# A change to a kernel

A Trainium2 kernel in raw Bass for eight cores. Each change is traced through the code before it is run; then its result is given, and at the end why.

## The inputs

From the reference program:

~~~python
kernel_name = 'mk_seq_postln_d1_jaxref_4096_18357c'
def setup_inputs(seed: int = 0):
    np.random.seed(seed)
    _w = jnp.asarray
    def _L0_attn_setup():
        import jax, jax.numpy as jnp
        import numpy as np
        NUM_HEADS = 32
        NUM_KV_HEADS = 8
        HEAD_DIM = 128
        HIDDEN = 4096
        BLOCK_SIZE = 16
        NUM_BLOCKS = 512
        BLOCKS_PER_REQ = 256
        B, S = (1, 2048)
        ROPE_BASE = 10000.0
        def _rope_cos_sin(seq_len, dim, dtype):
            inv_freq = 1.0 / ROPE_BASE ** (jnp.arange(0, dim, 2, dtype=jnp.float32) / dim)
            t = jnp.arange(seq_len, dtype=jnp.float32)
            freqs = jnp.outer(t, inv_freq)
            emb = jnp.concatenate([freqs, freqs], -1)
            return (jnp.cos(emb).astype(dtype), jnp.sin(emb).astype(dtype))
        def _rotate_half(x):
            d = x.shape[-1] // 2
            return jnp.concatenate([-x[..., d:], x[..., :d]], axis=-1)
        key = jax.random.key(seed)
        ks = jax.random.split(key, 6)
        sc = 0.02
        return {'hidden_states': jax.random.normal(ks[0], (B, S, HIDDEN), jnp.float32), 'k_cache': jax.random.normal(ks[1], (NUM_BLOCKS, NUM_KV_HEADS, BLOCK_SIZE, HEAD_DIM), jnp.float32), 'v_cache': jax.random.normal(ks[2], (NUM_BLOCKS, NUM_KV_HEADS, BLOCK_SIZE, HEAD_DIM), jnp.float32), 'Wq': jax.random.normal(ks[3], (HIDDEN, HIDDEN), jnp.float32) * sc, 'Wo': jax.random.normal(ks[4], (HIDDEN, HIDDEN), jnp.float32) * sc, 'block_table': jax.random.randint(ks[5], (BLOCKS_PER_REQ,), 0, NUM_BLOCKS, jnp.int32)}
    _L0_attn_in = _L0_attn_setup()
    def _L0_ffn_setup():
        import jax, jax.numpy as jnp
        import numpy as np
        UNITS = 4096
        INPUT_SIZE = 4096
        COMPRESSED = INPUT_SIZE * UNITS // 8
        key = jax.random.key(seed)
        k1, k2 = jax.random.split(key)
        x = jax.random.normal(k1, (2, 4096, INPUT_SIZE), dtype=jnp.float32)
        kernel = jax.random.randint(k2, (COMPRESSED,), -1, 2, dtype=jnp.int32).astype(jnp.int8)
        return {'x': x, 'kernel': kernel}
    _L0_ffn_in = _L0_ffn_setup()
    _d = {
        "L0_attn_hidden_states": _L0_attn_in["hidden_states"],
        "L0_attn_k_cache": _L0_attn_in["k_cache"],
        "L0_attn_v_cache": _L0_attn_in["v_cache"],
        "L0_attn_Wq": _L0_attn_in["Wq"],
        "L0_attn_Wo": _L0_attn_in["Wo"],
        "L0_attn_block_table": _L0_attn_in["block_table"],
        "L0_ffn_kernel": _L0_ffn_in["kernel"],
    }
    _x0 = _d["L0_attn_hidden_states"]
    _d["L0_attn_hidden_states"] = jax.random.normal(jax.random.fold_in(jax.random.key(seed), 1), (4, 4096, 4096), dtype=_x0.dtype)
    del _x0
    return _d
~~~

## The kernel

This version passes the check below.

~~~python
import contextlib
import numpy as np
import ml_dtypes
import concourse.bass as bass
import concourse.mybir as mybir
from concourse.bass import IndirectOffsetOnAxis
from concourse.bass_utils import run_bass_kernel_spmd
F32 = mybir.dt.float32
BF16 = mybir.dt.bfloat16
I32 = mybir.dt.int32
I8 = mybir.dt.int8
AF = mybir.ActivationFunctionType
ALU = mybir.AluOpType
NCORES = 8
T = 2048
D = 4096
G = 4
TG = T // G
NRT = TG // 128
NH = 32
HD = 128
NKV = 8
NBLK, BS, NSEL = 512, 16, 256
SCALE = float(np.float32(1.0) / np.float32(np.sqrt(np.float32(128.0))))
CSHIFT = 10.0
EPS = 1e-5
SEQ = 4096
NPAIR = 2 * NKV
NU = 32
_NC_CACHE = None
def _host_tables(core):
    inv_freq = (np.float32(1.0) /
                np.power(np.float32(10000.0),
                         np.arange(0, HD, 2, dtype=np.float32) / np.float32(HD)))
    t = np.arange(SEQ, dtype=np.float32)
    freqs = np.outer(t, inv_freq).astype(np.float32)
    emb = np.concatenate([freqs, freqs], -1)
    cos = np.cos(emb).astype(np.float32)
    sin = np.sin(emb).astype(np.float32)
    off = (core % 2) * T
    return (np.ascontiguousarray(cos[off:off + T].T).astype(ml_dtypes.bfloat16),
            np.ascontiguousarray(sin[off:off + T].T).astype(ml_dtypes.bfloat16))
def _prot():
    p = np.zeros((128, 128), dtype=np.float32)
    for s in range(64):
        p[s, s + 64] = 1.0
    for s in range(64, 128):
        p[s, s - 64] = -1.0
    return p.astype(ml_dtypes.bfloat16)
class _Mem:
    pass
SEMS = (
    "d_const", "d_gather", "d_gstore", "d_vr", "d_x0", "d_x", "d_wq", "d_wo",
    "d_wt0", "d_wt1", "d_wt2", "d_wt3", "d_wtst",
    "d_cs", "d_xt", "d_js0", "d_js1", "d_kv0", "d_kv1", "d_col0", "d_col1",
    "d_z", "d_row", "d_x1b", "d_fk",
    "p_q", "p_rot", "p_s", "p_ctx", "p_sum", "p_bc", "p_o", "p_f",
    "a_q", "a_e", "a_bc", "a_std",
    "v_mul", "v_qt", "v_acc", "v_ctx", "v_rec", "v_nrm", "v_o", "v_ln", "v_var", "v_row",
    "v_f",
    "g_acc",
)
def sync_program(e, m):
    e.dma_start(out=m.onec[:, :], in_=m.ones_col).then_inc(m.d_const, 16)
    e.dma_start(out=m.oner[:, :], in_=m.ones_row).then_inc(m.d_const, 16)
    e.dma_start(out=m.prot[:, :], in_=m.prot_c).then_inc(m.d_const, 16)
    e.dma_start(out=m.konst[:, :], in_=m.konst_c).then_inc(m.d_const, 16)
    e.dma_start(out=m.idx[:, :], in_=m.bt_in.rearrange("(b p) -> p b", p=128),
                allow_slow_non_contiguous=True).then_inc(m.d_const, 16)
    slab_g3 = m.slab[:, :].rearrange("p (h rd) -> p h rd", rd=BS * HD)
    n = 0
    for dst in (m.kg, m.vgo):
        for b in range(2):
            n += 1
            e.wait_ge(m.d_gather, 16 * n)
            e.dma_start(
                out=dst[:, b * 128:(b + 1) * 128, :, :].rearrange("h i r d -> i h (r d)"),
                in_=slab_g3).then_inc(m.d_gstore, 16)
    e.wait_ge(m.d_gstore, 64)
    for hk in range(NKV):
        e.dma_start(out=m.vg[hk, :, :, :],
                    in_=m.vgo[hk, :, :, :].rearrange("(c a) r d -> (a r) c d", a=8)
                    ).then_inc(m.d_vr, 16)
    def build_wT(w16, wTs, obw, first):
        def store(dc):
            s = dc % 4
            e.wait_ge(m.d_wt[s], 16 * ((first + dc) // 4 + 1))
            e.dma_start(out=wTs[:, :, dc, :].rearrange("ob p o -> p ob o"),
                        in_=m.slab[:, s * 4096:(s + 1) * 4096].rearrange(
                            "p (ob o) -> p ob o", o=obw)).then_inc(m.d_wtst, 16)
        for dc in range(32):
            s = dc % 4
            if dc >= 4:
                e.wait_ge(m.d_wtst, 16 * (first + dc - 1))
            e.dma_start(out=m.slab[:, s * 4096:(s + 1) * 4096],
                        in_=w16[:, dc * 128:(dc + 1) * 128], transpose=True
                        ).then_inc(m.d_wt[s], 16)
            if dc >= 1:
                store(dc - 1)
        store(31)
    e.wait_ge(m.d_wq, 64)
    build_wT(m.wq16, m.wqTs, 128, 0)
    for g in range(G):
        if g:
            e.wait_ge(m.v_row, 4 * g)
        e.dma_start(out=m.cosg[:, :], in_=m.cos_in[:, g * TG:(g + 1) * TG]
                    ).then_inc(m.d_cs, 16)
        e.dma_start(out=m.sing[:, :], in_=m.sin_in[:, g * TG:(g + 1) * TG]
                    ).then_inc(m.d_cs, 16)
        if g == 0:
            e.wait_ge(m.d_x0, 16)
        else:
            e.wait_ge(m.d_x, 48)
        for dc in range(32):
            e.dma_start(out=m.xcar[:, dc * TG:(dc + 1) * TG],
                        in_=m.x16[g * TG:(g + 1) * TG, dc * 128:(dc + 1) * 128],
                        transpose=True).then_inc(m.d_xt, 16)
        for jblk in range(NH):
            par = jblk % 2
            if g == 0 and jblk == 0:
                e.wait_ge(m.d_wtst, 16 * 32)
            if jblk >= 2:
                e.wait_ge(m.p_q, g * NH + jblk - 1)
            e.dma_start(out=m.slab[:, par * 4096:(par + 1) * 4096].rearrange(
                            "p (dc j) -> p dc j", j=128),
                        in_=m.wqTs[jblk, :, :, :]).then_inc(m.d_js[par], 16)
        for hk in range(NKV):
            par = hk % 2
            base = par * 8192
            if hk >= 2:
                e.wait_ge(m.p_sum, g * NPAIR + 2 * (hk - 1))
            elif g == 0 and hk == 0:
                e.wait_ge(m.d_vr, 16 * NKV)
            e.dma_start(out=m.kvw[:, base:base + 4096],
                        in_=m.kg[hk, :, :, :].rearrange("i r d -> (i r) d"),
                        transpose=True).then_inc(m.d_kv[par], 16)
            e.dma_start(out=m.kvw[:, base + 4096:base + 8192],
                        in_=m.vg[hk, :, :, :].rearrange("p c d -> p (c d)")
                        ).then_inc(m.d_kv[par], 16)
        if g == 0:
            e.wait_ge(m.d_wo, 64)
            e.wait_ge(m.p_sum, NPAIR)
            build_wT(m.wo16, m.woTs, 256, 32)
        for oblk in range(16):
            par = oblk % 2
            if oblk < 2:
                e.wait_ge(m.p_q, (g + 1) * NH)
                e.wait_ge(m.d_wtst, 16 * 64)
            else:
                e.wait_ge(m.p_o, g * 64 + (oblk - 1) * NRT)
            e.dma_start(out=m.slab[:, par * 8192:(par + 1) * 8192].rearrange(
                            "p (c o) -> p c o", o=256),
                        in_=m.woTs[oblk, :, :, :]).then_inc(m.d_col[par], 16)
        for rt in range(NRT):
            k = g * NRT + rt
            rows = slice(g * TG + rt * 128, g * TG + (rt + 1) * 128)
            if rt == 0:
                e.wait_ge(m.v_o, (g + 1) * 64)
            else:
                e.wait_ge(m.d_row, 16 * k)
                e.wait_ge(m.d_x1b, 16 * k)
            e.dma_start(out=m.z[:, :], in_=m.x_in[rows, :]).then_inc(m.d_z, 16)
            e.wait_ge(m.v_row, k + 1)
            e.dma_start(out=m.x1f[rows, :], in_=m.z[:, :]).then_inc(m.d_row, 16)
    e.wait_ge(m.d_x1b, 16 * 16)
    e.wait_ge(m.d_row, 16 * 16)
    for g in range(G):
        if g:
            e.wait_ge(m.p_f, g * NRT * 2)
        for ic in range(32):
            e.dma_start(out=m.xcar[:, ic * TG:(ic + 1) * TG],
                        in_=m.x1b[g * TG:(g + 1) * TG, ic * 128:(ic + 1) * 128],
                        transpose=True).then_inc(m.d_xt, 16)
        for rt in range(NRT):
            k = g * NRT + rt
            rows = slice(g * TG + rt * 128, g * TG + (rt + 1) * 128)
            e.wait_ge(m.d_row, 16 * (16 + k))
            e.dma_start(out=m.z[:, :], in_=m.x1f[rows, :]).then_inc(m.d_z, 16)
            e.wait_ge(m.v_row, 16 + k + 1)
            e.dma_start(out=m.y_out[rows, :], in_=m.z[:, :]).then_inc(m.d_row, 16)
    e.wait_ge(m.d_const, 16 * 5)
    e.wait_ge(m.d_x, 16 * 3)
    e.wait_ge(m.d_wq, 16 * 4)
    e.wait_ge(m.d_wo, 16 * 4)
    e.wait_ge(m.d_cs, 16 * 2 * G)
    e.wait_ge(m.d_xt, 16 * 32 * 2 * G)
    e.wait_ge(m.d_x1b, 16 * 16)
    e.wait_ge(m.d_fk, 16 * 4)
    e.wait_ge(m.d_row, 16 * 32)
def gpsimd_program(e, m):
    e.dma_start(out=m.x16[0:TG, :], in_=m.x_in[0:TG, :]).then_inc(m.d_x0, 16)
    for i in range(4):
        e.dma_start(out=m.wq16[i * 1024:(i + 1) * 1024, :],
                    in_=m.wq_in[i * 1024:(i + 1) * 1024, :]).then_inc(m.d_wq, 16)
    for i in range(1, G):
        e.dma_start(out=m.x16[i * TG:(i + 1) * TG, :], in_=m.x_in[i * TG:(i + 1) * TG, :]
                    ).then_inc(m.d_x, 16)
    e.wait_ge(m.d_const, 16 * 5)
    n = 0
    for src in (m.kc_in, m.vc_in):
        for b in range(2):
            if n:
                e.wait_ge(m.d_gstore, 16 * n)
            n += 1
            e.indirect_dma_start(m.slab[:, :], None,
                                 src.rearrange("b h r d -> b (h r d)"),
                                 IndirectOffsetOnAxis(m.idx[:, b:b + 1], 0)
                                 ).then_inc(m.d_gather, 16)
    e.wait_ge(m.d_wq, 64)
    for i in range(4):
        e.dma_start(out=m.wo16[i * 1024:(i + 1) * 1024, :],
                    in_=m.wo_in[i * 1024:(i + 1) * 1024, :]).then_inc(m.d_wo, 16)
    for g in range(G):
        for pr in range(NPAIR):
            n = g * NPAIR + pr
            for j in range(3, NU, 4):
                u = n * NU + j
                eb = m.ebuf[:, 3 * 1024:4 * 1024]
                e.wait_ge(m.a_e, u + 1)
                if j == 3:
                    if n:
                        e.wait_ge(m.p_sum, n)
                    e.tensor_copy(m.accg[:, :], eb).then_inc(m.g_acc, 1)
                else:
                    e.wait_ge(m.g_acc, u // 4)
                    e.tensor_add(m.accg[:, :], m.accg[:, :], eb).then_inc(m.g_acc, 1)
        for rt in range(NRT):
            rows = slice(g * TG + rt * 128, g * TG + (rt + 1) * 128)
            e.wait_ge(m.v_row, g * NRT + rt + 1)
            e.dma_start(out=m.x1b[rows, :], in_=m.z[:, :]).then_inc(m.d_x1b, 16)
    for c in range(4):
        e.dma_start(out=m.kvw[:, c * 4096:(c + 1) * 4096],
                    in_=m.fk_in[c * 128:(c + 1) * 128, :]).then_inc(m.d_fk, 16)
def tensor_program(e, m):
    PA = m.PA
    def broadcast_sums(n):
        e.wait_ge(m.v_rec, n)
        e.matmul(PA[:, 3072:3584], m.oner[:, :], m.recip[0:1, 0:512], start=True, stop=True)
        e.matmul(PA[:, 3584:4096], m.oner[:, :], m.recip[0:1, 512:1024], start=True,
                 stop=True).then_inc(m.p_bc, 1)
    for g in range(G):
        if g:
            e.wait_ge(m.v_row, 4 * g)
        else:
            e.wait_ge(m.d_const, 16 * 5)
        e.wait_ge(m.d_xt, 16 * 32 * (g + 1))
        for jblk in range(NH):
            q = g * NH + jblk
            par = jblk % 2
            js = m.slab[:, par * 4096:(par + 1) * 4096]
            qp = PA[:, par * TG:(par + 1) * TG]
            e.wait_ge(m.d_js[par], 16 * (q // 2 + 1))
            if jblk >= 2:
                e.wait_ge(m.a_q, q - 1)
            for dc in range(31):
                e.matmul(qp, js[:, dc * 128:(dc + 1) * 128], m.xcar[:, dc * TG:(dc + 1) * TG],
                         start=(dc == 0), stop=False)
            e.matmul(qp, js[:, 31 * 128:32 * 128], m.xcar[:, 31 * TG:32 * TG],
                     start=False, stop=True).then_inc(m.p_q, 1)
            e.wait_ge(m.a_q, q + 1)
            if jblk >= 2:
                e.wait_ge(m.v_mul, q - 1)
            e.matmul(PA[:, 2048 + par * TG:2048 + (par + 1) * TG], m.prot[:, :],
                     m.qraw[:, par * TG:(par + 1) * TG], start=True, stop=True
                     ).then_inc(m.p_rot, 1)
        e.wait_ge(m.v_qt, (g + 1) * NH)
        for pr in range(NPAIR):
            n = g * NPAIR + pr
            hk = pr // 2
            h0 = 2 * pr
            kbase = (hk % 2) * 8192
            if pr % 2 == 0:
                e.wait_ge(m.d_kv[hk % 2], 32 * (g * 4 + hk // 2 + 1))
            def scores(j):
                u = n * NU + j
                kchunk = m.kvw[:, kbase + j * 128:kbase + (j + 1) * 128]
                s0 = (j % 2) * 1024
                if u >= 2:
                    e.wait_ge(m.a_e, u - 1)
                e.matmul(PA[:, s0:s0 + TG], kchunk, m.qTar[:, h0 * TG:(h0 + 1) * TG],
                         start=True, stop=True)
                e.matmul(PA[:, s0 + TG:s0 + 2 * TG], kchunk,
                         m.qTar[:, (h0 + 1) * TG:(h0 + 2) * TG], start=True, stop=True
                         ).then_inc(m.p_s, 1)
            scores(0)
            for j in range(NU):
                u = n * NU + j
                if j + 1 < NU:
                    scores(j + 1)
                if j == 4 and pr:
                    broadcast_sums(n)
                eb = m.ebuf[:, (j % 4) * 1024:(j % 4 + 1) * 1024]
                vchunk = m.kvw[:, kbase + 4096 + j * 128:kbase + 4096 + (j + 1) * 128]
                e.wait_ge(m.a_e, u + 1)
                if j == 0 and n:
                    e.wait_ge(m.v_ctx, n)
                e.matmul(PA[:, 2048:2048 + TG], vchunk, eb[:, 0:TG], start=(j == 0),
                         stop=(j == 31))
                e.matmul(PA[:, 2048 + TG:2048 + 2 * TG], vchunk, eb[:, TG:2 * TG],
                         start=(j == 0), stop=(j == 31)).then_inc(m.p_ctx, 1)
            e.wait_ge(m.v_acc, 24 * (n + 1))
            e.wait_ge(m.g_acc, 8 * (n + 1))
            if n:
                e.wait_ge(m.a_bc, n)
            for half in range(2):
                o = half * 512
                tail = PA[0:1, 3072 + o:3072 + o + 512]
                e.matmul(tail, m.onec[:, :], m.acc[:, o:o + 512], start=True, stop=False)
                e.matmul(tail, m.onec[:, :], m.acc[:, 1024 + o:1024 + o + 512], start=False,
                         stop=False)
                if half == 0:
                    e.matmul(tail, m.onec[:, :], m.accg[:, o:o + 512], start=False, stop=True)
                else:
                    e.matmul(tail, m.onec[:, :], m.accg[:, o:o + 512], start=False, stop=True
                             ).then_inc(m.p_sum, 1)
        broadcast_sums((g + 1) * NPAIR)
        e.wait_ge(m.v_nrm, (g + 1) * NPAIR)
        for oblk in range(16):
            par = oblk % 2
            e.wait_ge(m.d_col[par], 16 * (g * 8 + oblk // 2 + 1))
            for rt in range(NRT):
                t = g * 64 + oblk * NRT + rt
                slot = t % 8
                pt = PA[:, slot * 512:slot * 512 + 256]
                if oblk * NRT + rt >= 8:
                    e.wait_ge(m.v_o, t - 7)
                for c in range(31):
                    e.matmul(pt, m.xcar[:, c * TG + rt * 128:c * TG + (rt + 1) * 128],
                             m.slab[:, par * 8192 + c * 256:par * 8192 + (c + 1) * 256],
                             start=(c == 0), stop=False)
                e.matmul(pt, m.xcar[:, 31 * TG + rt * 128:31 * TG + (rt + 1) * 128],
                         m.slab[:, par * 8192 + 31 * 256:par * 8192 + 32 * 256],
                         start=False, stop=True).then_inc(m.p_o, 1)
    e.wait_ge(m.v_row, 16)
    e.wait_ge(m.d_fk, 16 * 4)
    for g in range(G):
        e.wait_ge(m.d_xt, 16 * 32 * (G + g + 1))
        for rt in range(NRT):
            for half in range(2):
                k = (g * NRT + rt) * 2 + half
                pb = half * 2048
                if k >= 2:
                    e.wait_ge(m.v_f, k - 1)
                for ic in range(32):
                    for nn in range(4):
                        mm = e.matmul(
                            PA[:, pb + nn * 512:pb + (nn + 1) * 512],
                            m.xcar[:, ic * TG + rt * 128:ic * TG + (rt + 1) * 128],
                            m.kvw[:, (ic % 4) * 4096 + pb + nn * 512:
                                  (ic % 4) * 4096 + pb + (nn + 1) * 512],
                            start=(ic == 0), stop=(ic == 31))
                mm.then_inc(m.p_f, 1)
def scalar_program(e, m):
    PA = m.PA
    def copy_broadcast(n):
        e.wait_ge(m.p_bc, n)
        e.copy(m.z[:, 0:1024], PA[:, 3072:4096]).then_inc(m.a_bc, 1)
    def deviation(k):
        e.wait_ge(m.v_var, k + 1)
        e.activation(m.stdv[:, :], m.varv[:, :], AF.Sqrt, m.konst[:, 1:2], 1.0 / D
                     ).then_inc(m.a_std, 1)
    e.wait_ge(m.d_const, 16 * 5)
    for g in range(G):
        for jblk in range(NH):
            q = g * NH + jblk
            par = jblk % 2
            e.wait_ge(m.p_q, q + 1)
            if jblk >= 2:
                e.wait_ge(m.p_rot, q - 1)
                e.wait_ge(m.v_mul, q - 1)
            e.copy(m.qraw[:, par * TG:(par + 1) * TG], PA[:, par * TG:(par + 1) * TG]
                   ).then_inc(m.a_q, 1)
        if g:
            e.wait_ge(m.d_x1b, 16 * 4 * g)
            e.wait_ge(m.d_row, 16 * 4 * g)
        e.wait_ge(m.v_qt, (g + 1) * NH)
        for pr in range(NPAIR):
            n = g * NPAIR + pr
            for j in range(NU):
                u = n * NU + j
                if j == 4 and pr:
                    copy_broadcast(n)
                e.wait_ge(m.p_s, u + 1)
                if u >= 4:
                    e.wait_ge(m.p_ctx, u - 3)
                    if j % 4 == 3:
                        e.wait_ge(m.g_acc, u // 4)
                    else:
                        e.wait_ge(m.v_acc, 3 * (u // 4 - 1) + j % 4 + 1)
                s0 = (j % 2) * 1024
                e.activation(m.ebuf[:, (j % 4) * 1024:(j % 4 + 1) * 1024],
                             PA[:, s0:s0 + 1024], AF.Exp, m.konst[:, 0:1], SCALE
                             ).then_inc(m.a_e, 1)
        copy_broadcast((g + 1) * NPAIR)
        for rt in range(NRT):
            deviation(g * NRT + rt)
    for k in range(16, 32):
        deviation(k)
def vector_program(e, m):
    PA = m.PA
    ln = 0
    def normalize(n):
        h0 = 2 * ((n - 1) % NPAIR)
        e.wait_ge(m.p_sum, n)
        e.reciprocal(m.recip[:, :], PA[0:1, 3072:4096]).then_inc(m.v_rec, 1)
        e.wait_ge(m.a_bc, n)
        e.wait_ge(m.v_ctx, n)
        e.tensor_mul(m.xcar[:, h0 * TG:(h0 + 1) * TG], m.xcar[:, h0 * TG:(h0 + 1) * TG],
                     m.z[:, 0:TG])
        e.tensor_mul(m.xcar[:, (h0 + 1) * TG:(h0 + 2) * TG],
                     m.xcar[:, (h0 + 1) * TG:(h0 + 2) * TG], m.z[:, TG:2 * TG]
                     ).then_inc(m.v_nrm, 1)
    def layer_norm(k, junk):
        nonlocal ln
        e.wait_ge(m.v_ln, ln)
        e.tensor_scalar_mul(m.mean[:, :], m.mean[:, :], 1.0 / D).then_inc(m.v_ln, 1)
        ln += 1
        e.wait_ge(m.v_ln, ln)
        e.tensor_scalar(m.z[:, :], m.z[:, :], m.mean[:, 0:1], None, op0=ALU.subtract
                        ).then_inc(m.v_ln, 1)
        ln += 1
        e.wait_ge(m.v_ln, ln)
        e.scalar_tensor_tensor(junk, m.z[:, :], 1.0, m.z[:, :], ALU.mult, ALU.mult,
                               accum_out=m.varv[:, :]).then_inc(m.v_var, 1)
        e.wait_ge(m.a_std, k + 1)
        e.reciprocal(m.rstd[:, :], m.stdv[:, :]).then_inc(m.v_ln, 1)
        ln += 1
        e.wait_ge(m.v_ln, ln)
        e.tensor_scalar(m.z[:, :], m.z[:, :], m.rstd[:, 0:1], None, op0=ALU.mult
                        ).then_inc(m.v_row, 1)
    for g in range(G):
        if g:
            e.wait_ge(m.d_x1b, 16 * 4 * g)
            e.wait_ge(m.d_row, 16 * 4 * g)
        e.wait_ge(m.d_cs, 32 * (g + 1))
        for jblk in range(NH):
            q = g * NH + jblk
            par = jblk % 2
            rp = PA[:, 2048 + par * TG:2048 + (par + 1) * TG]
            t0 = m.z[:, par * TG:(par + 1) * TG]
            t1 = m.z[:, 1024 + par * TG:1024 + (par + 1) * TG]
            e.wait_ge(m.p_rot, q + 1)
            if q >= 2:
                e.wait_ge(m.v_qt, q - 1)
            e.tensor_mul(t1, rp, m.sing[:, :])
            e.wait_ge(m.a_q, q + 1)
            e.tensor_mul(t0, m.qraw[:, par * TG:(par + 1) * TG], m.cosg[:, :]
                         ).then_inc(m.v_mul, 1)
            e.wait_ge(m.v_mul, q + 1)
            e.tensor_add(m.qTar[:, jblk * TG:(jblk + 1) * TG], t0, t1).then_inc(m.v_qt, 1)
        for pr in range(NPAIR):
            n = g * NPAIR + pr
            h0 = 2 * pr
            for j in range(NU):
                if j == 4 and pr:
                    normalize(n)
                if j % 4 == 3:
                    continue
                u = n * NU + j
                v = 3 * (u // 4) + j % 4
                eb = m.ebuf[:, (j % 4) * 1024:(j % 4 + 1) * 1024]
                acc = m.acc[:, 1024:2048] if j % 4 == 1 else m.acc[:, 0:1024]
                e.wait_ge(m.a_e, u + 1)
                if j < 2:
                    if n:
                        e.wait_ge(m.p_sum, n)
                    e.tensor_copy(acc, eb).then_inc(m.v_acc, 1)
                else:
                    e.wait_ge(m.v_acc, {0: v, 1: v - 2, 2: v - 1}[j % 4])
                    e.tensor_add(acc, acc, eb).then_inc(m.v_acc, 1)
            e.wait_ge(m.p_ctx, NU * (n + 1))
            if pr:
                e.wait_ge(m.v_nrm, n)
            e.tensor_copy(m.xcar[:, h0 * TG:(h0 + 1) * TG], PA[:, 2048:2048 + TG])
            e.tensor_copy(m.xcar[:, (h0 + 1) * TG:(h0 + 2) * TG],
                          PA[:, 2048 + TG:2048 + 2 * TG]).then_inc(m.v_ctx, 1)
        normalize((g + 1) * NPAIR)
        for t in range(64):
            oblk, rt = t // NRT, t % NRT
            k = g * 64 + t
            slot = k % 8
            e.wait_ge(m.p_o, k + 1)
            e.tensor_copy(m.attnb[:, rt * D + oblk * 256:rt * D + (oblk + 1) * 256],
                          PA[:, slot * 512:slot * 512 + 256]).then_inc(m.v_o, 1)
        e.wait_ge(m.v_o, (g + 1) * 64)
        for rt in range(NRT):
            k = g * NRT + rt
            e.wait_ge(m.d_z, 16 * (k + 1))
            e.scalar_tensor_tensor(m.z[:, :], m.z[:, :], 1.0, m.attnb[:, rt * D:(rt + 1) * D],
                                   ALU.mult, ALU.add, accum_out=m.mean[:, :]
                                   ).then_inc(m.v_ln, 1)
            ln += 1
            layer_norm(k, m.attnb[:, rt * D:(rt + 1) * D])
    for k in range(16):
        e.wait_ge(m.d_z, 16 * (16 + k + 1))
        for half in range(2):
            pb = half * 2048
            e.wait_ge(m.p_f, 2 * k + half + 1)
            e.scalar_tensor_tensor(m.z[:, pb:pb + 2048], m.z[:, pb:pb + 2048], 1.0,
                                   PA[:, pb:pb + 2048], ALU.mult, ALU.add,
                                   accum_out=(m.mean, m.var2)[half][:, :]
                                   ).then_inc(m.v_f, 1)
        e.wait_ge(m.v_f, 2 * k + 2)
        e.tensor_add(m.mean[:, :], m.mean[:, :], m.var2[:, :]).then_inc(m.v_ln, 1)
        ln += 1
        layer_norm(16 + k, m.attnb[:, 0:D])
def build_nc():
    nc = bass.Bass("TRN2", target_bir_lowering=False)
    m = _Mem()
    def dram(name, shape, dtype, kind="Internal"):
        return nc.dram_tensor(name, shape, dtype, kind=kind).ap()
    m.x_in = dram("x_in", [T, D], F32, "ExternalInput")
    m.wq_in = dram("wq_in", [D, D], F32, "ExternalInput")
    m.wo_in = dram("wo_in", [D, D], F32, "ExternalInput")
    m.kc_in = dram("kc_in", [NBLK, NKV, BS, HD], F32, "ExternalInput")
    m.vc_in = dram("vc_in", [NBLK, NKV, BS, HD], F32, "ExternalInput")
    m.bt_in = dram("bt_in", [NSEL], I32, "ExternalInput")
    m.fk_in = dram("fk_in", [512, D], I8, "ExternalInput")
    m.cos_in = dram("cos_in", [HD, T], BF16, "ExternalInput")
    m.sin_in = dram("sin_in", [HD, T], BF16, "ExternalInput")
    m.y_out = dram("y_out", [T, D], F32, "ExternalOutput")
    m.x16 = dram("x16_s", [T, D], BF16)
    m.wq16 = dram("wq16_s", [D, D], BF16)
    m.wo16 = dram("wo16_s", [D, D], BF16)
    m.wqTs = dram("wqT_s", [32, 128, 32, 128], BF16)
    m.woTs = dram("woT_s", [16, 128, 32, 256], BF16)
    m.kg = dram("kg_s", [NKV, NSEL, BS, HD], BF16)
    m.vgo = dram("vgo_s", [NKV, NSEL, BS, HD], BF16)
    m.vg = dram("vg_s", [NKV, 128, 32, HD], BF16)
    m.x1f = dram("x1f_s", [T, D], F32)
    m.x1b = dram("x1b_s", [T, D], BF16)
    m.ones_col = nc.inline_tensor(np.ones((128, 1), dtype=np.float32), name="ones_col").ap()
    m.ones_row = nc.inline_tensor(np.ones((1, 128), dtype=np.float32), name="ones_row").ap()
    m.prot_c = nc.inline_tensor(_prot(), name="prot_c").ap()
    m.konst_c = nc.inline_tensor(
        np.tile(np.array([[-CSHIFT, EPS, 0.0, 0.0]], dtype=np.float32), (128, 1)),
        name="konst_c").ap()
    sbt = nc.alloc_sbuf_tensor
    m.qTar = sbt("qTar", [128, NH * TG], BF16)
    m.xcar = sbt("xcar", [128, 32 * TG], BF16)
    m.kvw = sbt("kvw", [128, 16384], BF16)
    m.slab = sbt("slab", [128, 16384], BF16)
    m.ebuf = sbt("ebuf", [128, 4 * 1024], BF16)
    m.acc = sbt("acc", [128, 2 * 1024], F32)
    m.accg = sbt("accg", [128, 1024], F32)
    m.attnb = sbt("attnb", [128, NRT * D], BF16)
    m.z = sbt("z", [128, D], F32)
    m.qraw = sbt("qraw", [128, 2 * TG], BF16)
    m.cosg = sbt("cosg", [128, TG], BF16)
    m.sing = sbt("sing", [128, TG], BF16)
    m.idx = sbt("idx", [128, 2], I32)
    m.onec = sbt("onec", [128, 1], F32)
    m.oner = sbt("oner", [1, 128], F32)
    m.prot = sbt("prot", [128, 128], BF16)
    m.konst = sbt("konst", [128, 4], F32)
    m.recip = sbt("recip", [1, 1024], F32)
    m.mean = sbt("mean", [128, 1], F32)
    m.var2 = sbt("var2", [128, 1], F32)
    m.varv = sbt("varv", [128, 1], F32)
    m.stdv = sbt("stdv", [128, 1], F32)
    m.rstd = sbt("rstd", [128, 1], F32)
    m.PA = nc.alloc_psum_tensor("PA", [128, 4096], F32)
    with contextlib.ExitStack() as es:
        s = {name: es.enter_context(nc.semaphore(name)) for name in SEMS}
        m.d_const, m.d_gather, m.d_gstore, m.d_vr = (
            s["d_const"], s["d_gather"], s["d_gstore"], s["d_vr"])
        m.d_x0, m.d_x, m.d_wq, m.d_wo = s["d_x0"], s["d_x"], s["d_wq"], s["d_wo"]
        m.d_wt = [s["d_wt0"], s["d_wt1"], s["d_wt2"], s["d_wt3"]]
        m.d_wtst, m.d_cs, m.d_xt = s["d_wtst"], s["d_cs"], s["d_xt"]
        m.d_js = [s["d_js0"], s["d_js1"]]
        m.d_kv = [s["d_kv0"], s["d_kv1"]]
        m.d_col = [s["d_col0"], s["d_col1"]]
        m.d_z, m.d_row, m.d_x1b, m.d_fk = s["d_z"], s["d_row"], s["d_x1b"], s["d_fk"]
        m.p_q, m.p_rot, m.p_s, m.p_ctx = s["p_q"], s["p_rot"], s["p_s"], s["p_ctx"]
        m.p_sum, m.p_bc, m.p_o, m.p_f = s["p_sum"], s["p_bc"], s["p_o"], s["p_f"]
        m.a_q, m.a_e, m.a_bc, m.a_std = s["a_q"], s["a_e"], s["a_bc"], s["a_std"]
        m.v_mul, m.v_qt, m.v_acc, m.v_ctx = s["v_mul"], s["v_qt"], s["v_acc"], s["v_ctx"]
        m.v_rec, m.v_nrm, m.v_o, m.v_ln = s["v_rec"], s["v_nrm"], s["v_o"], s["v_ln"]
        m.v_var, m.v_row, m.v_f, m.g_acc = s["v_var"], s["v_row"], s["v_f"], s["g_acc"]
        with nc.Block() as block:
            @block.sync
            def _(e):
                sync_program(e, m)
            @block.gpsimd
            def _(e):
                gpsimd_program(e, m)
            @block.tensor
            def _(e):
                tensor_program(e, m)
            @block.vector
            def _(e):
                vector_program(e, m)
            @block.scalar
            def _(e):
                scalar_program(e, m)
    return nc
def _get_nc():
    global _NC_CACHE
    if _NC_CACHE is None:
        _NC_CACHE = build_nc()
    return _NC_CACHE
def kernel(L0_attn_hidden_states, L0_attn_k_cache, L0_attn_v_cache,
           L0_attn_Wq, L0_attn_Wo, L0_attn_block_table, L0_ffn_kernel):
    x = np.ascontiguousarray(np.asarray(L0_attn_hidden_states, dtype=np.float32)
                             .reshape(16384, D))
    wq = np.ascontiguousarray(np.asarray(L0_attn_Wq, dtype=np.float32))
    wo = np.ascontiguousarray(np.asarray(L0_attn_Wo, dtype=np.float32))
    kc = np.ascontiguousarray(np.asarray(L0_attn_k_cache, dtype=np.float32))
    vc = np.ascontiguousarray(np.asarray(L0_attn_v_cache, dtype=np.float32))
    bt = np.ascontiguousarray(np.asarray(L0_attn_block_table, dtype=np.int32))
    fk = np.ascontiguousarray(np.asarray(L0_ffn_kernel, dtype=np.int8).reshape(512, D))
    nc = _get_nc()
    in_maps = []
    for c in range(NCORES):
        cosT, sinT = _host_tables(c)
        in_maps.append({
            "x_in": np.ascontiguousarray(x[c * T:(c + 1) * T]),
            "wq_in": wq, "wo_in": wo, "kc_in": kc, "vc_in": vc,
            "bt_in": bt, "fk_in": fk,
            "cos_in": cosT, "sin_in": sinT,
        })
    res = run_bass_kernel_spmd(nc, in_maps, core_ids=list(range(NCORES)))
    out = np.concatenate([np.asarray(r["y_out"]) for r in res.results], axis=0)
    return out.reshape(4, 4096, 4096)
if __name__ == "__main__":
    build_nc()
    print("build ok")
~~~

## The check

Each version is built for the chip and then run in the instruction-level simulator with its race detector on. The run must end, and the outputs must be finite and agree with the reference within bounds. A version can fail by a data race, a semaphore race, a deadlock, NaN or inf, wrong values, a read of memory that it has not written, or a refusal by the build. The simulator fills memory that was never written with NaN and refuses most reads of bytes that still belong to an earlier tile.

## Change 1, to the kernel above

~~~diff
--- before.py
+++ after.py
@@ -47,17 +47,28 @@
     for s in range(64, 128):
         p[s, s - 64] = -1.0
     return p.astype(ml_dtypes.bfloat16)
+def _x_item(g, i):
+    return i if g == 0 else 76 + 12 * (g - 1) + i
+def _wq_item(j):
+    return 4 + j
+def _k_item(g, hk):
+    return 36 + 5 * hk if g == 0 else 80 + 12 * (g - 1) + hk
+def _wo_item(j):
+    return 36 + 5 * (j // 4) + 1 + j % 4
+_K_ITEMS = frozenset(_k_item(g, hk) for g in range(G) for hk in range(NKV))
+def _rows_staged(k):
+    return sum(1 for i in range(k % 4, k + 1, 4) if i not in _K_ITEMS)
 class _Mem:
     pass
 SEMS = (
-    "d_const", "d_gather", "d_gstore", "d_vr", "d_x0", "d_x", "d_wq", "d_wo",
-    "d_wt0", "d_wt1", "d_wt2", "d_wt3", "d_wtst",
+    "d_const", "d_stg0", "d_stg1", "d_stg2", "d_stg3", "d_tr0", "d_tr1", "d_tr2", "d_tr3",
+    "d_kst0", "d_kst1", "d_wtst",
     "d_cs", "d_xt", "d_js0", "d_js1", "d_kv0", "d_kv1", "d_col0", "d_col1",
     "d_z", "d_row", "d_x1b", "d_fk",
     "p_q", "p_rot", "p_s", "p_ctx", "p_sum", "p_bc", "p_o", "p_f",
     "a_q", "a_e", "a_bc", "a_std",
     "v_mul", "v_qt", "v_acc", "v_ctx", "v_rec", "v_nrm", "v_o", "v_ln", "v_var", "v_row",
-    "v_f",
+    "v_f", "v_idx",
     "g_acc",
 )
 def sync_program(e, m):
@@ -67,39 +78,27 @@
     e.dma_start(out=m.konst[:, :], in_=m.konst_c).then_inc(m.d_const, 16)
     e.dma_start(out=m.idx[:, :], in_=m.bt_in.rearrange("(b p) -> p b", p=128),
                 allow_slow_non_contiguous=True).then_inc(m.d_const, 16)
-    slab_g3 = m.slab[:, :].rearrange("p (h rd) -> p h rd", rd=BS * HD)
-    n = 0
-    for dst in (m.kg, m.vgo):
-        for b in range(2):
-            n += 1
-            e.wait_ge(m.d_gather, 16 * n)
-            e.dma_start(
-                out=dst[:, b * 128:(b + 1) * 128, :, :].rearrange("h i r d -> i h (r d)"),
-                in_=slab_g3).then_inc(m.d_gstore, 16)
-    e.wait_ge(m.d_gstore, 64)
-    for hk in range(NKV):
-        e.dma_start(out=m.vg[hk, :, :, :],
-                    in_=m.vgo[hk, :, :, :].rearrange("(c a) r d -> (a r) c d", a=8)
-                    ).then_inc(m.d_vr, 16)
-    def build_wT(w16, wTs, obw, first):
-        def store(dc):
-            s = dc % 4
-            e.wait_ge(m.d_wt[s], 16 * ((first + dc) // 4 + 1))
-            e.dma_start(out=wTs[:, :, dc, :].rearrange("ob p o -> p ob o"),
-                        in_=m.slab[:, s * 4096:(s + 1) * 4096].rearrange(
-                            "p (ob o) -> p ob o", o=obw)).then_inc(m.d_wtst, 16)
-        for dc in range(32):
-            s = dc % 4
-            if dc >= 4:
-                e.wait_ge(m.d_wtst, 16 * (first + dc - 1))
-            e.dma_start(out=m.slab[:, s * 4096:(s + 1) * 4096],
-                        in_=w16[:, dc * 128:(dc + 1) * 128], transpose=True
-                        ).then_inc(m.d_wt[s], 16)
-            if dc >= 1:
-                store(dc - 1)
-        store(31)
-    e.wait_ge(m.d_wq, 64)
-    build_wT(m.wq16, m.wqTs, 128, 0)
+    def quarter(k):
+        return m.attnb[:, (k % 4) * 4096:(k % 4 + 1) * 4096]
+    def store_wq(j):
+        k = _wq_item(j)
+        e.wait_ge(m.d_tr[k % 4], 16 * (k // 4 + 1))
+        e.dma_start(out=m.wqTs[j, :, :, :].rearrange("p c j -> p (c j)"),
+                    in_=m.slab[:, (j % 2) * 4096:(j % 2 + 1) * 4096]).then_inc(m.d_wtst, 16)
+    def store_wo(j):
+        k = _wo_item(j)
+        e.wait_ge(m.d_tr[k % 4], 16 * (k // 4 + 1))
+        e.dma_start(out=m.woTs[j, :, :, :].rearrange("p c o -> p (c o)"),
+                    in_=m.slab[:, (j % 4) * 4096:(j % 4 + 1) * 4096]).then_inc(m.d_wtst, 16)
+    def load_k(g, hk):
+        k = _k_item(g, hk)
+        n = g * NKV + hk
+        base = (hk % 2) * 8192
+        e.wait_ge(m.d_kst[n % 2], 32 * (n // 2 + 1))
+        if n >= 2:
+            e.wait_ge(m.p_sum, 2 * (n - 1))
+        e.dma_start(out=m.kvw[:, base:base + 4096].rearrange("p (c q) -> p c q", q=128),
+                    in_=quarter(k), transpose=True).then_inc(m.d_tr[k % 4], 16)
     for g in range(G):
         if g:
             e.wait_ge(m.v_row, 4 * g)
@@ -107,40 +106,51 @@
                     ).then_inc(m.d_cs, 16)
         e.dma_start(out=m.sing[:, :], in_=m.sin_in[:, g * TG:(g + 1) * TG]
                     ).then_inc(m.d_cs, 16)
-        if g == 0:
-            e.wait_ge(m.d_x0, 16)
-        else:
-            e.wait_ge(m.d_x, 48)
-        for dc in range(32):
-            e.dma_start(out=m.xcar[:, dc * TG:(dc + 1) * TG],
-                        in_=m.x16[g * TG:(g + 1) * TG, dc * 128:(dc + 1) * 128],
-                        transpose=True).then_inc(m.d_xt, 16)
+        for i in range(NRT):
+            k = _x_item(g, i)
+            e.wait_ge(m.d_stg[k % 4], 16 * _rows_staged(k))
+            e.dma_start(out=m.xcar[:, :].rearrange("p (c t) -> p c t", t=TG)[
+                            :, :, i * 128:(i + 1) * 128],
+                        in_=quarter(k), transpose=True).then_inc(m.d_tr[k % 4], 16)
         for jblk in range(NH):
             par = jblk % 2
-            if g == 0 and jblk == 0:
-                e.wait_ge(m.d_wtst, 16 * 32)
+            js = m.slab[:, par * 4096:(par + 1) * 4096]
             if jblk >= 2:
                 e.wait_ge(m.p_q, g * NH + jblk - 1)
-            e.dma_start(out=m.slab[:, par * 4096:(par + 1) * 4096].rearrange(
-                            "p (dc j) -> p dc j", j=128),
-                        in_=m.wqTs[jblk, :, :, :]).then_inc(m.d_js[par], 16)
+            if g == 0:
+                k = _wq_item(jblk)
+                e.wait_ge(m.d_stg[k % 4], 16 * _rows_staged(k))
+                if jblk >= 2:
+                    e.wait_ge(m.d_wtst, 16 * (jblk - 1))
+                e.dma_start(out=js.rearrange("p (dc j) -> p dc j", j=128), in_=quarter(k),
+                            transpose=True).then_inc(m.d_tr[k % 4], 16)
+                if jblk:
+                    store_wq(jblk - 1)
+            else:
+                e.dma_start(out=js.rearrange("p (dc j) -> p dc j", j=128),
+                            in_=m.wqTs[jblk, :, :, :]).then_inc(m.d_js[par], 16)
+        if g == 0:
+            store_wq(NH - 1)
+        load_k(g, 0)
         for hk in range(NKV):
-            par = hk % 2
-            base = par * 8192
-            if hk >= 2:
-                e.wait_ge(m.p_sum, g * NPAIR + 2 * (hk - 1))
-            elif g == 0 and hk == 0:
-                e.wait_ge(m.d_vr, 16 * NKV)
-            e.dma_start(out=m.kvw[:, base:base + 4096],
-                        in_=m.kg[hk, :, :, :].rearrange("i r d -> (i r) d"),
-                        transpose=True).then_inc(m.d_kv[par], 16)
-            e.dma_start(out=m.kvw[:, base + 4096:base + 8192],
-                        in_=m.vg[hk, :, :, :].rearrange("p c d -> p (c d)")
-                        ).then_inc(m.d_kv[par], 16)
+            if hk + 1 < NKV:
+                load_k(g, hk + 1)
+            if g == 0:
+                for j in range(4 * hk, 4 * hk + 4):
+                    k = _wo_item(j)
+                    e.wait_ge(m.d_stg[k % 4], 16 * _rows_staged(k))
+                    if j < 2:
+                        e.wait_ge(m.p_q, NH)
+                        e.wait_ge(m.d_wtst, 16 * NH)
+                    elif j >= 4:
+                        e.wait_ge(m.d_wtst, 16 * (NH + j - 3))
+                    e.dma_start(out=m.slab[:, (j % 4) * 4096:(j % 4 + 1) * 4096].rearrange(
+                                    "p (c o) -> p c o", o=128),
+                                in_=quarter(k), transpose=True).then_inc(m.d_tr[k % 4], 16)
+                    if j:
+                        store_wo(j - 1)
         if g == 0:
-            e.wait_ge(m.d_wo, 64)
-            e.wait_ge(m.p_sum, NPAIR)
-            build_wT(m.wo16, m.woTs, 256, 32)
+            store_wo(31)
         for oblk in range(16):
             par = oblk % 2
             if oblk < 2:
@@ -148,9 +158,10 @@
                 e.wait_ge(m.d_wtst, 16 * 64)
             else:
                 e.wait_ge(m.p_o, g * 64 + (oblk - 1) * NRT)
-            e.dma_start(out=m.slab[:, par * 8192:(par + 1) * 8192].rearrange(
-                            "p (c o) -> p c o", o=256),
-                        in_=m.woTs[oblk, :, :, :]).then_inc(m.d_col[par], 16)
+            for h in range(2):
+                e.dma_start(out=m.slab[:, par * 8192 + h * 4096:par * 8192 + (h + 1) * 4096],
+                            in_=m.woTs[2 * oblk + h, :, :, :].rearrange("p c o -> p (c o)")
+                            ).then_inc(m.d_col[par], 16)
         for rt in range(NRT):
             k = g * NRT + rt
             rows = slice(g * TG + rt * 128, g * TG + (rt + 1) * 128)
@@ -179,41 +190,56 @@
             e.wait_ge(m.v_row, 16 + k + 1)
             e.dma_start(out=m.y_out[rows, :], in_=m.z[:, :]).then_inc(m.d_row, 16)
     e.wait_ge(m.d_const, 16 * 5)
-    e.wait_ge(m.d_x, 16 * 3)
-    e.wait_ge(m.d_wq, 16 * 4)
-    e.wait_ge(m.d_wo, 16 * 4)
     e.wait_ge(m.d_cs, 16 * 2 * G)
-    e.wait_ge(m.d_xt, 16 * 32 * 2 * G)
+    e.wait_ge(m.d_xt, 16 * 32 * G)
     e.wait_ge(m.d_x1b, 16 * 16)
     e.wait_ge(m.d_fk, 16 * 4)
     e.wait_ge(m.d_row, 16 * 32)
 def gpsimd_program(e, m):
-    e.dma_start(out=m.x16[0:TG, :], in_=m.x_in[0:TG, :]).then_inc(m.d_x0, 16)
-    for i in range(4):
-        e.dma_start(out=m.wq16[i * 1024:(i + 1) * 1024, :],
-                    in_=m.wq_in[i * 1024:(i + 1) * 1024, :]).then_inc(m.d_wq, 16)
-    for i in range(1, G):
-        e.dma_start(out=m.x16[i * TG:(i + 1) * TG, :], in_=m.x_in[i * TG:(i + 1) * TG, :]
-                    ).then_inc(m.d_x, 16)
-    e.wait_ge(m.d_const, 16 * 5)
-    n = 0
-    for src in (m.kc_in, m.vc_in):
+    def stage(k, src):
+        if k >= 4:
+            e.wait_ge(m.d_tr[k % 4], 16 * (k // 4))
+        e.dma_start(out=m.attnb[:, (k % 4) * 4096:(k % 4 + 1) * 4096], in_=src
+                    ).then_inc(m.d_stg[k % 4], 16)
+    def gather_kv(g, hk):
+        k = _k_item(g, hk)
+        n = g * NKV + hk
+        base = (hk % 2) * 8192 + 4096
+        e.wait_ge(m.d_tr[k % 4], 16 * (k // 4))
         for b in range(2):
-            if n:
-                e.wait_ge(m.d_gstore, 16 * n)
-            n += 1
-            e.indirect_dma_start(m.slab[:, :], None,
-                                 src.rearrange("b h r d -> b (h r d)"),
-                                 IndirectOffsetOnAxis(m.idx[:, b:b + 1], 0)
-                                 ).then_inc(m.d_gather, 16)
-    e.wait_ge(m.d_wq, 64)
-    for i in range(4):
-        e.dma_start(out=m.wo16[i * 1024:(i + 1) * 1024, :],
-                    in_=m.wo_in[i * 1024:(i + 1) * 1024, :]).then_inc(m.d_wo, 16)
+            o = (k % 4) * 4096 + b * 2048
+            e.indirect_dma_start(m.attnb[:, o:o + 2048], None,
+                                 m.kc_in.rearrange("b h r d -> (b h) (r d)"),
+                                 IndirectOffsetOnAxis(m.idxh[:, b * 8 + hk:b * 8 + hk + 1], 0)
+                                 ).then_inc(m.d_kst[n % 2], 16)
+        for b in range(2):
+            o = base + b * 2048
+            e.indirect_dma_start(m.kvw[:, o:o + 2048], None,
+                                 m.vc_in.rearrange("b h r d -> (b h) (r d)"),
+                                 IndirectOffsetOnAxis(m.idxh[:, b * 8 + hk:b * 8 + hk + 1], 0)
+                                 ).then_inc(m.d_kv[n % 2], 16)
     for g in range(G):
+        if g:
+            e.wait_ge(m.v_row, 4 * g)
+            e.wait_ge(m.d_x1b, 16 * 4 * g)
+        for i in range(NRT):
+            stage(_x_item(g, i), m.x_in[g * TG + i * 128:g * TG + (i + 1) * 128, :])
+        if g == 0:
+            for j in range(NH):
+                stage(_wq_item(j), m.wq_in[j * 128:(j + 1) * 128, :])
+            e.wait_ge(m.v_idx, 16)
+        gather_kv(g, 0)
         for pr in range(NPAIR):
             n = g * NPAIR + pr
+            if pr == 0:
+                gather_kv(g, 1)
             for j in range(3, NU, 4):
+                if j == 7 and pr % 2 == 0:
+                    if 0 < pr < NPAIR - 2:
+                        gather_kv(g, pr // 2 + 1)
+                    if g == 0:
+                        for w in range(2 * pr, 2 * pr + 4):
+                            stage(_wo_item(w), m.wo_in[w * 128:(w + 1) * 128, :])
                 u = n * NU + j
                 eb = m.ebuf[:, 3 * 1024:4 * 1024]
                 e.wait_ge(m.a_e, u + 1)
@@ -243,13 +269,19 @@
             e.wait_ge(m.v_row, 4 * g)
         else:
             e.wait_ge(m.d_const, 16 * 5)
-        e.wait_ge(m.d_xt, 16 * 32 * (g + 1))
+        for i in range(NRT):
+            k = _x_item(g, i)
+            e.wait_ge(m.d_tr[k % 4], 16 * (k // 4 + 1))
         for jblk in range(NH):
             q = g * NH + jblk
             par = jblk % 2
             js = m.slab[:, par * 4096:(par + 1) * 4096]
             qp = PA[:, par * TG:(par + 1) * TG]
-            e.wait_ge(m.d_js[par], 16 * (q // 2 + 1))
+            if g == 0:
+                k = _wq_item(jblk)
+                e.wait_ge(m.d_tr[k % 4], 16 * (k // 4 + 1))
+            else:
+                e.wait_ge(m.d_js[par], 16 * (q // 2 - 15))
             if jblk >= 2:
                 e.wait_ge(m.a_q, q - 1)
             for dc in range(31):
@@ -270,6 +302,8 @@
             h0 = 2 * pr
             kbase = (hk % 2) * 8192
             if pr % 2 == 0:
+                k = _k_item(g, hk)
+                e.wait_ge(m.d_tr[k % 4], 16 * (k // 4 + 1))
                 e.wait_ge(m.d_kv[hk % 2], 32 * (g * 4 + hk // 2 + 1))
             def scores(j):
                 u = n * NU + j
@@ -317,7 +351,8 @@
         e.wait_ge(m.v_nrm, (g + 1) * NPAIR)
         for oblk in range(16):
             par = oblk % 2
-            e.wait_ge(m.d_col[par], 16 * (g * 8 + oblk // 2 + 1))
+            cs = m.slab[:, par * 8192:(par + 1) * 8192].rearrange("p (h c o) -> p c h o", h=2, o=128)
+            e.wait_ge(m.d_col[par], 32 * (g * 8 + oblk // 2 + 1))
             for rt in range(NRT):
                 t = g * 64 + oblk * NRT + rt
                 slot = t % 8
@@ -326,15 +361,15 @@
                     e.wait_ge(m.v_o, t - 7)
                 for c in range(31):
                     e.matmul(pt, m.xcar[:, c * TG + rt * 128:c * TG + (rt + 1) * 128],
-                             m.slab[:, par * 8192 + c * 256:par * 8192 + (c + 1) * 256],
+                             cs[:, c, :, :],
                              start=(c == 0), stop=False)
                 e.matmul(pt, m.xcar[:, 31 * TG + rt * 128:31 * TG + (rt + 1) * 128],
-                         m.slab[:, par * 8192 + 31 * 256:par * 8192 + 32 * 256],
+                         cs[:, 31, :, :],
                          start=False, stop=True).then_inc(m.p_o, 1)
     e.wait_ge(m.v_row, 16)
     e.wait_ge(m.d_fk, 16 * 4)
     for g in range(G):
-        e.wait_ge(m.d_xt, 16 * 32 * (G + g + 1))
+        e.wait_ge(m.d_xt, 16 * 32 * (g + 1))
         for rt in range(NRT):
             for half in range(2):
                 k = (g * NRT + rt) * 2 + half
@@ -428,6 +463,11 @@
         e.wait_ge(m.v_ln, ln)
         e.tensor_scalar(m.z[:, :], m.z[:, :], m.rstd[:, 0:1], None, op0=ALU.mult
                         ).then_inc(m.v_row, 1)
+    e.wait_ge(m.d_const, 16 * 5)
+    for b in range(2):
+        for hk in range(NKV):
+            e.tensor_scalar(m.idxh[:, b * 8 + hk:b * 8 + hk + 1], m.idx[:, b:b + 1], 8, hk,
+                            op0=ALU.mult, op1=ALU.add).then_inc(m.v_idx, 1)
     for g in range(G):
         if g:
             e.wait_ge(m.d_x1b, 16 * 4 * g)
@@ -519,14 +559,8 @@
     m.cos_in = dram("cos_in", [HD, T], BF16, "ExternalInput")
     m.sin_in = dram("sin_in", [HD, T], BF16, "ExternalInput")
     m.y_out = dram("y_out", [T, D], F32, "ExternalOutput")
-    m.x16 = dram("x16_s", [T, D], BF16)
-    m.wq16 = dram("wq16_s", [D, D], BF16)
-    m.wo16 = dram("wo16_s", [D, D], BF16)
     m.wqTs = dram("wqT_s", [32, 128, 32, 128], BF16)
-    m.woTs = dram("woT_s", [16, 128, 32, 256], BF16)
-    m.kg = dram("kg_s", [NKV, NSEL, BS, HD], BF16)
-    m.vgo = dram("vgo_s", [NKV, NSEL, BS, HD], BF16)
-    m.vg = dram("vg_s", [NKV, 128, 32, HD], BF16)
+    m.woTs = dram("woT_s", [32, 128, 32, 128], BF16)
     m.x1f = dram("x1f_s", [T, D], F32)
     m.x1b = dram("x1b_s", [T, D], BF16)
     m.ones_col = nc.inline_tensor(np.ones((128, 1), dtype=np.float32), name="ones_col").ap()
@@ -549,6 +583,7 @@
     m.cosg = sbt("cosg", [128, TG], BF16)
     m.sing = sbt("sing", [128, TG], BF16)
     m.idx = sbt("idx", [128, 2], I32)
+    m.idxh = sbt("idxh", [128, 16], I32)
     m.onec = sbt("onec", [128, 1], F32)
     m.oner = sbt("oner", [1, 128], F32)
     m.prot = sbt("prot", [128, 128], BF16)
@@ -562,10 +597,10 @@
     m.PA = nc.alloc_psum_tensor("PA", [128, 4096], F32)
     with contextlib.ExitStack() as es:
         s = {name: es.enter_context(nc.semaphore(name)) for name in SEMS}
-        m.d_const, m.d_gather, m.d_gstore, m.d_vr = (
-            s["d_const"], s["d_gather"], s["d_gstore"], s["d_vr"])
-        m.d_x0, m.d_x, m.d_wq, m.d_wo = s["d_x0"], s["d_x"], s["d_wq"], s["d_wo"]
-        m.d_wt = [s["d_wt0"], s["d_wt1"], s["d_wt2"], s["d_wt3"]]
+        m.d_const, m.v_idx = s["d_const"], s["v_idx"]
+        m.d_stg = [s["d_stg0"], s["d_stg1"], s["d_stg2"], s["d_stg3"]]
+        m.d_tr = [s["d_tr0"], s["d_tr1"], s["d_tr2"], s["d_tr3"]]
+        m.d_kst = [s["d_kst0"], s["d_kst1"]]
         m.d_wtst, m.d_cs, m.d_xt = s["d_wtst"], s["d_cs"], s["d_xt"]
         m.d_js = [s["d_js0"], s["d_js1"]]
         m.d_kv = [s["d_kv0"], s["d_kv1"]]
~~~

### Trace

1. Hunks in diff order.
 - Item numbering: x(0,i)=0..3, wq=4..35, K(0,hk)=36+5hk, wo fills the gaps in 37..75. For g≥1 there are four x items from 76+12(g-1) and eight K items from 80+12(g-1). `_rows_staged` counts non-K items of one slot.
 - SEMS: `d_stg0..3`, `d_tr0..3`, `d_kst0..1`, `v_idx` are added; gather, x, weight and vr semaphores go.
 - Sync: DRAM staging is removed; `store_wq`, `store_wo`, `load_k` are added; x, wq, K and wo are transposed from `attnb` quarters.
 - Sync: column loads become two halves into `slab`, and the final waits shrink.
 - GpSimd: `stage` casts rows into quarters; `gather_kv` gathers K to `attnb` and V to `kvw`; both are interleaved with the accumulation.
 - Tensor: waits move to `d_tr`, `d_js`, `d_col`, and the moving operand becomes `cs[:, c, :, :]`.
 - Vector: 16 index computations into `idxh`.
 - Allocation: `woTs` is reshaped, five scratch tensors are dropped, `idxh` is added.

2. Space. Five 32768-byte tensors give 163840. `ebuf` 8192, `acc` 8192, `accg` 4096, `z` 16384, `qraw` 2048, `cosg` and `sing` 2048 bring it to 204800. The small ones (`idx` 8, `idxh` 64, `onec` 4, `oner` 512, `prot` 256, `konst` 16, `recip` 4096, five at 4) add 4976. The total is 209776 bytes, against 224-16, about 208 KiB, in the Trainium skill's SBUF page. It fits.

3. Indices. `idx*8+hk` is at most 511*8+7=4095, exact in the fp32 ALU. The source `"b h r d -> (b h) (r d)"` has 4096 rows of 2048, matching a 2048-wide destination. GpSimd waits `v_idx` 16 and there are exactly 16 increments, after `d_const` 80. Every column of `idxh` is written before a gather reads it.

4. Layouts. Does K still pair with V? The quarter holds block q on partition q, with columns b*2048+r*128+d. The 3-D transpose output gives column c*128+q with c=16b+r. V chunk c holds block q, row r of half b. The key permutation is the same on both sides, and there is no mask, so softmax is unaffected. For wq, `js[p, dc, j]` is Wq[128*jblk+j, 128*dc+p], as `wqTs` held before. For wo, `woTs[2*oblk+h]` lands at h*4096, and the `p (h c o) -> p c h o` view picks 2x128 columns for the 256-wide `pt`. The values agree. Whether the builder takes the 3-D transpose form from SBUF is not settled by the printed lines.

5. First trips of staging. `stage(0..3)` needs no wait. `stage(4)` waits `d_tr[0]>=16`, met by x item 0's transpose. Sync waits `d_stg[0]>=16` for item 0 and 32 for item 4. Middle trip, wq j=16, k=20: `stage` waits `d_tr[0]>=80`, from items 0,4,8,12,16, all transposed earlier in sync order. The last one, k=35, waits `d_tr[3]>=128`, from items 3..31. At most one transfer per slot is in flight on each semaphore, so no partial count can be mistaken.

6. `slab` reuse in g=0. At jblk=2, sync waits `p_q` 1 and `d_wtst` 16, so both the matmuls and store 0 are done with slot 0. At jblk=31 it waits `p_q` 30 and `d_wtst` 480, and only stores 0..29 have been issued by then. The count is exact, and the overwrite is ordered.

7. First K gather, k=36, slot 0. `e.wait_ge(m.d_tr[k % 4], 16 * (k // 4))` asks 144. Slot 0 has items 0,4,...,32, nine transposes, so 144 arrives. The gather raises `d_kst[0]` to 32, and `load_k(0,0)` proceeds. Its transpose adds item 36 to slot 0.

8. Second K gather, k=`_k_item(0,1)`=41, slot 1. GpSimd reaches it by `if pr == 0: gather_kv(g, 1)`, before the j loop of pair 0. The wait is `d_tr[1] >= 16*10 = 160`. Which items raise `d_tr[1]`? Item 1 (x), then wq items 5,9,13,17,21,25,29,33. That is nine, or 144. The tenth is item 37, which is `_wo_item(0)`.

9. Can item 37 be transposed by then? Its staging is `stage(_wo_item(w), ...)` with w=0, inside `if j == 7 and pr % 2 == 0`, later in the same GpSimd program. So GpSimd is blocked on an item that it has yet to stage itself. On the other side, sync's hk=0 trip runs `load_k(g, hk + 1)` first, which waits `d_kst[1] >= 32`, raised only by this gather. The wo loop `for j in range(4 * hk, 4 * hk + 4)` follows it. Sync is therefore stuck too, ahead of item 37's transpose.

10. Could another increment supply the missing 16? `d_tr` is raised by x, wq, K and wo transposes only. Item 36 raises slot 0. x items of g=1 start at 76, far later. Nothing reaches slot 1, so `d_tr[1]` stays at 144 on every schedule.

11. Effect on the rest. Tensor can run pair 0's scores, since K item 36 and its V have landed. ScalarE at j=7 (u=7) waits `g_acc >= 1`, but GpSimd never copies the j=3 tile. The score stream stops, `p_sum` never rises, and no engine completes.

12. Remaining places, briefly. The later `attnb` overwrite by the output projection sits behind `d_col`, whose loads wait `d_wtst` 1024, so all wo transposes are past. For g≥1 staging waits `v_row` and `d_x1b`. `d_js` thresholds: q=32 gives 16*(16-15)=16, which matches the first load of g=1. In g≥1, K(1,1)=81 needs 20 slot-1 items, 1..77, where 77 is an x item transposed already; the cycle is peculiar to g=0.

13. Weighing. Up to the second K gather, the waits order the accesses and no data race appears. The circular wait on item 37 through `d_tr[1]` is met on every schedule, before any output row. A builder refusal of the 3-D SBUF transpose or the 3-D moving operand is only a possibility. The forecast is a hang.

Verdict before the run: it deadlocks (chance of passing: 2 in 100).

### Result

The version deadlocked.

~~~text
DeadlockException: Deadlock detected!
simulate(): machine quiescent with 5 timeline(s) still parked — deadlock:
  Core 0: PL waits for SP, SP waits for PL.
  Core 0: PL is stuck at I-1281 (EventSemaphore, just before kernel.py:211): d_tr1 (Sem106) is 144 and must be >= 160. SP I-252 (DmaTransposeAnt, kernel.py:100) would add 16, but comes 1 instruction after I-251, where SP is stuck; 18 more instructions would add to it.
  Core 0: SP is stuck at I-251 (EventSemaphore, just before kernel.py:100): d_kst1 (Sem110) is 0 and must be >= 32. PL I-1283 (DMACopy, kernel.py:211) would add 16, but comes 2 instructions after I-1281, where PL is stuck; 31 more instructions would add to it.
  Core 0: DVE is stuck at I-34025 (EventSemaphore, just before kernel.py:510): a_e (Sem133) is 7 and must be >= 9. ACT I-41063 (Activation, kernel.py:426) would add 1, but comes 1 instruction after I-41062, where ACT is stuck; 2040 more instructions would add to it.
  Core 0: PE is stuck at I-4461 (EventSemaphore, just before kernel.py:331): a_e (Sem133) is 7 and must be >= 8. ACT I-41063 (Activation, kernel.py:426) would add 1, but comes 1 instruction after I-41062, where ACT is stuck; 2040 more instructions would add to it.
  Core 0: ACT is stuck at I-41062 (EventSemaphore, just before kernel.py:426): g_acc (Sem148) is 0 and must be >= 1. PL I-1291 (TensorCopy, kernel.py:249) would add 1, but comes 10 instructions after I-1281, where PL is stuck; 511 more instructions would add to it.
~~~

## Trying a fix

Steps 8 and 9 found this: PL parks at d_tr1 144 below 160, SP at d_kst1 0 below 32. Item 46 repeats it behind item 42. Both engines must follow item order. Separately, `16 * (NH + j - 3)` leaves two issued stores uncounted on d_wtst; `j - 1` counts them.

~~~diff
--- before.py
+++ after.py
@@ -134,6 +134,4 @@
         load_k(g, 0)
         for hk in range(NKV):
-            if hk + 1 < NKV:
-                load_k(g, hk + 1)
             if g == 0:
                 for j in range(4 * hk, 4 * hk + 4):
@@ -144,5 +142,5 @@
                         e.wait_ge(m.d_wtst, 16 * NH)
                     elif j >= 4:
-                        e.wait_ge(m.d_wtst, 16 * (NH + j - 3))
+                        e.wait_ge(m.d_wtst, 16 * (NH + j - 1))
                     e.dma_start(out=m.slab[:, (j % 4) * 4096:(j % 4 + 1) * 4096].rearrange(
                                     "p (c o) -> p c o", o=128),
@@ -150,4 +148,6 @@
                     if j:
                         store_wo(j - 1)
+            if hk + 1 < NKV:
+                load_k(g, hk + 1)
         if g == 0:
             store_wo(31)
@@ -232,13 +232,11 @@
         for pr in range(NPAIR):
             n = g * NPAIR + pr
-            if pr == 0:
-                gather_kv(g, 1)
             for j in range(3, NU, 4):
                 if j == 7 and pr % 2 == 0:
-                    if 0 < pr < NPAIR - 2:
-                        gather_kv(g, pr // 2 + 1)
                     if g == 0:
                         for w in range(2 * pr, 2 * pr + 4):
                             stage(_wo_item(w), m.wo_in[w * 128:(w + 1) * 128, :])
+                    if pr < NPAIR - 2:
+                        gather_kv(g, pr // 2 + 1)
                 u = n * NU + j
                 eb = m.ebuf[:, 3 * 1024:4 * 1024]
~~~

Both engines now handle items 37 to 40 before 41, 42 to 45 before 46, and so on, so every slot wait looks back only. The V overwrite still follows the `p_sum` wait at j=3. At each wo wait exactly NH+j-1 stores have been issued, so the d_wtst count is exact. No allocation changes. The risk left is a race or a layout error in g=0's later items, which the hang hid. Chance of passing: 83 in 100.

The patched version passed the check.

The run confirms that the hang is gone; it was not made on a chip. The reordering cures it, giving up the gather of K and V 1 before pair 0, in g≥1 too, where nothing cycled. "Both engines must follow item order" is too strong: the items of one slot have to keep their order on each engine, and no earlier item that a wait counts may depend on that wait being passed. Renumbering `_k_item` and `_wo_item` to match the old issue order is another possible place for a fix. "At each wo wait exactly NH+j-1" fails at j=0: NH are issued. No run tested the `d_wtst` hunk alone.

## Why change 1 failed

A threshold taken from a shared slot numbering counts every earlier item of that slot, so neither the staging nor the transpose of such an item may itself depend on the wait being passed. The rule comes from the code's own waits. Before the change each gather after the first waited on `d_gstore` for stores of gathers already issued, and the weights had their own semaphores, so no gather waited for a weight transfer that lay behind it. A chip would hang too (not run), since the Trainium skill's page on hangs names unsatisfiable semaphore waits as a cause.

The trace in hindsight. The forecast was right, and by the real cause; steps 8 and 9 decided it and hold. Step 11 also predicted ACT's stop, as the message prints. One count in step 1 is false: it says that five scratch tensors are dropped, but the diff drops six (`x16`, `wq16`, `wo16`, `kg`, `vgo`, `vg`). Nothing in the forecast rests on it. The space sum of 209776 and the slot counts recount correctly, as does step 6's `d_wtst` count for wq. The trace leaves the wo threshold `16 * (NH + j - 3)` unexamined. Two later stores can be in flight on the same semaphore there. The first failure hid this place, and no run shows it failing. Step 12 leaves out that the same cycle recurs for hk 2 to 7 in g=0. The doubt in steps 4 and 13 about the 3-D SBUF transpose and the 3-D moving operand rested on unseen builder rules; the simulated run, and the patched version's pass, show that the builder accepts both.

To carry over. When one numbering of shared slots derives wait thresholds for several kinds of transfer, list the items in the order in which each queue issues them. Check that the item four earlier in the same slot is issued before the one that waits for it.
